# Masked cross-attention, then a routed top-two mixture of eight experts

A Trainium2 kernel in raw Bass, and a series of changes to it. Each change is traced through the code, then its result is given.

Each engine runs its own block of instructions, and only semaphores order the engines against each other. Sixteen batches pass through a software pipeline of turns: in turn b TensorE computes the head scores of batch b + 1, the transposed scores and outputs of batches b and b - 1, and the keys of batch b + 3. ScalarE makes the high halves of context, keys and attention rows and the exponentials, VectorE the maxima, keys and normalisation, Pool the low halves of context and keys, and SP stacks queries, keys, mask rows and maxima into three rings of `qs` and `ks`. All matmul results share the eight PSUM banks of `ps`, whose reuse is guarded by counts such as `vx_ready`, `an_ready` and `max_read`. After attention the tokens are normalised, routed and scattered into `sorted_x`, which is read in blocks of 256 rows by the expert steps.

## The inputs

The reference program's inputs, by name, type and shape:

~~~text
x: float32 [16, 112, 256]
ctx_1024: float32 [16, 375, 256]
mask_BxS2_ik0: int32 [16, 375]
L0_xattn_Wq: float32 [256, 256]
L0_xattn_bq: float32 [256]
L0_xattn_Wk: float32 [256, 256]
L0_xattn_bk: float32 [256]
L0_xattn_Wv: float32 [256, 256]
L0_xattn_bv: float32 [256]
L0_xattn_Wo: float32 [256, 256]
L0_xattn_bo: float32 [256]
L0_ffn_router_w: float32 [256, 8]
L0_ffn_w1: float32 [8, 256, 512]
L0_ffn_w2: float32 [8, 512, 256]
~~~

## The kernel

This version passes the check below. Parts that the changes do not touch are left out, as marked.

~~~python
from contextlib import ExitStack
import concourse.bass as bass
from concourse import mybir
F32 = mybir.dt.float32
F32R = mybir.dt.float32r
I32 = mybir.dt.int32
ALU = mybir.AluOpType
ACT = mybir.ActivationFunctionType
AX = mybir.AxisListType
P = 128
B, S, D = 16, 112, 256
C = 375
CP = C + 1
H, DK = 16, 16
E, F = 8, 512
KD = D // P
KF = F // P
KT = 3
CT = C // KT
PAIRS = H // 2
QUADS = H // 4
T = B * S
NT = T // P
GB = 4
NG = B // GB
SG = GB * S
TG = 2 * P
NTG = T // TG
TOP = 2
STEPS = T * TOP // TG + E - 1
LOOP_STEPS = (STEPS - 5) // 2
NEG = -1.0e9
NEG_HI = -1000079360.0
NEG_LO = NEG - NEG_HI
LN_EPS = 1e-5
GATE_EPS = 1e-9
PARTS = 3
HALF = H // 2
R_MASK, R_MAX, ROWS = 96, 98, 100
RINGS = 3
VC = 32
MAGIC = 0x5f3759df
BK_ST, BK_MAX, BK_KV, BK_OUT = 0, 3, 5, 7
BK_AT = BK_MAX + 1
BK_T, BK_LT, BK_L, BK_RANK, BK_Y = 6, 5, 4, 6, 4
N_FILLS = 8
class Batch:
    def __init__(self, i, off):
        self.i, self.off = i, off
        self.par, self.turn, self.n = off % 2, i + off // 2, 2 * i + off
        self.ring, self.lap = off % RINGS, off // RINGS
    def after(self, k):
        return Batch(self.i, self.off + k)
def xattn_moe_kernel(nc, x_rows, x_tiles, ctx_t, mask, wq_t, wk_t, wv_t, wo_t, bq, bk, bv, bo,
                     router_w, w1, w2, out):
    ctx = ExitStack()
    with ctx:
        def sem(name):
            return ctx.enter_context(nc.semaphore(name))
        base = (nc.sbuf_base + 63) // 64 * 64
        cursor = {"at": base, "top": base}
        def sb(name, shape, dt=F32):
            size = 4
            for n in shape[1:]:
                size *= n
            off = cursor["at"]
            cursor["at"] += (size + 63) // 64 * 64
            cursor["top"] = max(cursor["top"], cursor["at"])
            return nc.alloc_sbuf_tensor_at(name, shape, dt, offset=off)
# ... lines 70 to 88 left out
        wraw = [w_raw0[0][:, 0:2, 0:256], w_raw0[0][:, 0:2, 256:512],
                w_raw0[1][:, 0:2, :], w_raw0[1][:, 2:4, :]]
        shared = cursor["at"]
        xh = [sb(f"x_t_hi{p}", [P, KD, SG], F32R) for p in range(2)]
        xl = [sb(f"x_t_lo{p}", [P, KD, SG], F32R) for p in range(2)]
        q_end = cursor["at"]
        def expert_buffers(p):
            return (sb(f"w1_hi{p}", [P, KD, F], F32R), sb(f"w1_lo{p}", [P, KD, F], F32R),
                    sb(f"w2_hi{p}", [P, KF, D], F32R), sb(f"w2_lo{p}", [P, KF, D], F32R))
        cursor["at"] = shared
        expert_even = expert_buffers(0)
        cursor["at"] = max(q_end, cursor["at"])
        attn_start = cursor["at"]
        c_raw = [sb(f"ctx_raw{p}", [P, KD, CP]) for p in range(2)]
        ch = [sb(f"ctx_hi{p}", [P, KD, CP], F32R) for p in range(2)]
        cl = [sb(f"ctx_lo{p}", [P, KD, CP], F32R) for p in range(2)]
        keep = [sb(f"keep{p}", [P, CP]) for p in range(2)]
        m_all = sb("mask_all", [B, CP], I32)
        m_rows = sb("mask_rows", [B, 4, CP], F32R)
        masked = sb("masked", [B, CP])
        keep_all = sb("keep_all", [B, CP])
        kf = sb("k_f32", [P, KD, CP])
        kh = sb("k_hi", [P, KD, CP], F32R)
        kl = sb("k_lo", [P, KD, CP], F32R)
        ks = [sb(f"k_stack{p}", [P, HALF, CP], F32R) for p in range(RINGS - 1)]
        qs = [sb(f"q_stack{p}", [P, HALF, 2 * S], F32R) for p in range(RINGS - 1)]
        vx = [sb(f"v_wide{p}", [CT, KT, H, VC]) for p in range(2)]
        pf = [sb(f"probs{p}", [CT, KT, 4 * S]) for p in range(2)]
        ot = sb("out_t", [P, QUADS * S])
        neg_max = sb("neg_max", [S, H])
        mx_q = sb("max_cols", [S, 2, H], F32R)
        mx = sb("max_rows", [2 * H, S], F32R)
        rsum = sb("rsum", [S, H])
        ah = sb("attn_rows", [S, D])
        xr_at = cursor["at"]
        xr = sb("x_rows_sb", [S, B, D])
        qh = [sb(f"q_hi{p}", [P, KD, SG], F32R) for p in range(2)]
        ql = [sb(f"q_lo{p}", [P, KD, SG], F32R) for p in range(2)]
        qf = sb("q_f32", [P, KD, SG])
        queries_end, cursor["at"] = cursor["at"], xr_at
        ks.append(sb(f"k_stack{RINGS - 1}", [P, HALF, CP], F32R))
        qs.append(sb(f"q_stack{RINGS - 1}", [P, HALF, 2 * S], F32R))
        assert cursor["at"] <= xr_at + 4 * (B * D + KD * SG), "the last ring lies where x and the first q_hi were"
        cursor["at"] = queries_end
        cursor["at"] = attn_start
        x2 = sb("x2", [P, NT, D])
        assert cursor["at"] <= attn_start + 6 * KD * CP * 4, "x2 lies where the context's parts were"
        hf = [sb(f"h_f32{p}", [P, KF, TG]) for p in range(2)]
        hh = [sb(f"h_hi{p}", [P, KF, TG], F32R) for p in range(2)]
# ... lines 138 to 174 left out
        ps = ctx.enter_context(nc.psum_tensor("ps", [P, 8, 512], F32))
        mask_scratch = nc.dram_tensor("mask_scratch", [B, 4, CP], F32).ap()
        keep_scratch = nc.dram_tensor("keep_scratch", [B, CP], F32).ap()
        q_scratch = nc.dram_tensor("q_scratch", [KD, PARTS, P, T], F32).ap()
        sorted_x = nc.dram_tensor("sorted_x", [STEPS * TG, D], F32).ap()
        sorted_y = nc.dram_tensor("sorted_y", [STEPS * TG, D], F32).ap()
# ... lines 181 to 183 left out
        q_stacked = [sem(f"q_stacked{p}") for p in range(RINGS)]
        mx_stacked = [sem(f"mx_stacked{p}") for p in range(RINGS)]
        q_written = [sem(f"q_written{p}") for p in range(2)]
        bias_in, vo_bias_in, xr_first_in, xr_rest_in, x2_in, rw_in = (sem(n) for n in (
# ... lines 188 to 191 left out
            "wh_ready", "wl_ready", "rw_ready"))
        ch_ready, cl_ready = (sem(n) for n in ("ch_ready", "cl_ready"))
        keep_in = [sem(f"keep_in{p}") for p in range(2)]
        mask_in, mask_pad, masked_set, mask_rows_ready, mask_written = (sem(n) for n in (
            "mask_in", "mask_pad", "masked_set", "mask_rows_ready", "mask_written"))
        kproj_done, kf_ready, kh_ready, kl_ready = (sem(n) for n in (
            "kproj_done", "kf_ready", "kh_ready", "kl_ready"))
        vproj_done, vx_ready = (sem(n) for n in (
            "vproj_done", "vx_ready"))
        smax_done, max_read, max_split, maxt_done, mx_ready = (sem(n) for n in (
            "smax_done", "max_read", "max_split", "maxt_done", "mx_ready"))
        st_done, pf_ready, pv_done = (sem(n) for n in (
            "st_done", "pf_ready", "pv_done"))
        ot_ready, ott_done, rsum_ready, an_ready, at_done = (sem(n) for n in (
            "ot_ready", "ott_done", "rsum_ready", "an_ready", "at_done"))
        th_ready, tl_ready = (sem(n) for n in (
            "th_ready", "tl_ready"))
        stats_ready, mom_ready, std_ready, rstd_ready, xn_ready = (sem(n) for n in (
            "stats_ready", "mom_ready", "std_ready", "rstd_ready", "xn_ready"))
        xt_done, xh_ready, xl_ready = (sem(n) for n in (
# ... lines 212 to 236 left out
        def early(b, n):
            return isinstance(b.n, int) and b.n < n
        def has(b):
            return not isinstance(b.n, int) or 0 <= b.n < B
        def is_step(t):
            return not isinstance(t.n, int) or 0 <= t.n < STEPS
        def block_rows(rows_of, t):
            return rows_of[bass.ds(TG * t.n, TG), :].rearrange("(n p) d -> p n d", p=P)
        @block.sync
        def _(sp):
# ... lines 247 to 253 left out
            def load_keep(b):
                if not early(b, 2):
                    sp.wait_ge(kf_ready, KD * (b.n - 1))
                sp.dma_start(keep[b.par][:, :], keep_scratch[bass.ds(b.n, 1), :].to_broadcast([P, CP]))\
                    .then_inc(keep_in[b.par], 16)
            def stack_queries(b):
                if not early(b, RINGS):
                    sp.wait_ge(st_done, QUADS * (b.n - RINGS + 1))
                if b.n >= RINGS - 1:
                    sp.wait_ge(filled, N_FILLS)
                for a in range(2):
                    row = PARTS * DK * a
                    sp.dma_start(qs[b.ring][row:row + PARTS * DK, :, S * a:S * (a + 1)].bitcast(F32),
                                 q_scratch[a, :, :, S * b.n:S * (b.n + 1)]
                                 .rearrange("c (d q) n -> (c d) q n", q=HALF)).then_inc(q_stacked[b.ring], 16)
                sp.dma_start(ks[b.ring][R_MASK:ROWS, :, :].bitcast(F32),
                             mask_scratch[b.n:b.n + 1, :, :].rearrange("a p n -> p a n")
                             .to_broadcast([4, HALF, CP])).then_inc(q_stacked[b.ring], 16)
            def stack_keys(b):
                for c, src in enumerate((kh, kh, kl)):
                    if c != 1:
                        sp.wait_ge((kh_ready, kl_ready)[c // 2], b.n + 1)
                    for a in range(2):
                        row = DK * (PARTS * a + c)
                        sp.dma_start(ks[b.ring][row:row + DK, :, :].bitcast(F32), src[:, a, :].bitcast(F32))\
                            .then_inc(k_stacked[b.ring], 16)
            def stack_max(b):
                sp.wait_ge(mx_ready, b.n + 1)
                sp.dma_start(qs[b.ring][R_MAX:ROWS, :, :].bitcast(F32)
                             .rearrange("p q (a n) -> p (q a) n", a=2), mx[:, :].bitcast(F32))\
                    .then_inc(mx_stacked[b.ring], 16)
            def turn(b):
                if has(b.after(2)):
                    stack_queries(b.after(2))
                    stack_keys(b.after(2))
                if has(b.after(4)):
                    load_ctx(b.after(4))
                    load_keep(b.after(4))
                if has(b.after(1)):
                    stack_max(b.after(1))
            first = Batch(0, 0)
            def load_rows(group, done):
                sp.dma_start(xr[:, group, :], x_rows[group].rearrange("b s d -> s b d")).then_inc(done, 16)
            def load_weight(n, w):
                sp.dma_start(wraw[n], w.rearrange("k p n -> p k n")).then_inc(aw_in[n], 16)
# ... lines 299 to 305 left out
            second = first.after(1)
            sp.dma_start(m_all[:, 0:C], mask).then_inc(mask_in, 16)
            load_weight(0, wk_t)
            sp.wait_ge(zeros_set, 1)
# ... lines 310 to 315 left out
            sp.wait_ge(mask_rows_ready, 1)
            sp.dma_start(keep_scratch, keep_all[:, :]).then_inc(mask_written, 16)
            sp.dma_start(mask_scratch, m_rows[:, :, :].bitcast(F32)).then_inc(mask_written, 16)
            load_rows(slice(GB, B), xr_rest_in)
            sp.wait_ge(mask_written, 32)
# ... lines 321 to 350 left out
            sp.dma_start(sorted_x.rearrange("(n p) d -> p n d", p=P),
                         zeros[:, :].rearrange("p (a d) -> p a d", a=1).to_broadcast([P, STEPS * TG // P, D]))\
                .then_inc(zero_rows, 16)
            sp.wait_ge(table_ready, 1)
            def table(t):
                return slice(t.n, t.n + 1) if isinstance(t.n, int) else bass.ds(t.n, 1)
            def load_w(t, part, w, low_ready, arrived):
                e = sp.value_load(expert_of[0:1, table(t)], min_val=0, max_val=E - 1)
                if not early(t, 2):
                    sp.wait_ge(low_ready, t.n - 1)
                sp.dma_start(w_raw[t.par][part][:, :, :], w[bass.ds(e, 1), :, :, :].rearrange("a k p n -> p (a k) n"))\
                    .then_inc(arrived[t.par], 16)
            def load_w1(t):
                load_w(t, 0, w1, w1l_ready, w1_in)
            def load_w2(t):
                load_w(t, 1, w2, w2l_ready, w2_in)
            def load_block(t):
                if not early(t, 2):
                    sp.wait_ge(rt_done, t.n - 1)
                sp.dma_start(rows[t.par][:, :, :], block_rows(sorted_x, t))\
                    .then_inc(rows_in[t.par], 16)
            def step(t):
                if is_step(t.after(2)):
                    load_w1(t.after(2))
                    load_block(t.after(2))
                if is_step(t.after(1)):
                    load_w2(t.after(1))
# ... lines 378 to 397 left out
        def _(pool):
            pool.memset(m_all[:, C:CP], 0).then_inc(mask_pad, 1)
            for p in range(2):
                last = pool.memset(c_raw[p][:, :, C:CP], 0.0)
            last.then_inc(zeros_set, 1)
            pool.memset(eps_c[:, :], LN_EPS)
            pool.memset(ident[:, :], 0.0).then_inc(ident_set, 1)
            pool.wait_ge(ident_set, 1)
            pool.affine_select(out=ident[:, :], in_=ident[:, :], compare_op=ALU.not_equal, fill=1.0, base=0,
                               pattern=[[-1, P]], channel_multiplier=1).then_inc(ident_set, 1)
            pool.wait_ge(ident_set, 2)
            def ctx_low(b):
                pool.wait_ge(ch_ready, b.n + 1)
                pool.tensor_tensor(cl[b.par][:, :, :], c_raw[b.par][:, :, :], ch[b.par][:, :, :].bitcast(F32),
                                   ALU.subtract).then_inc(cl_ready, 1)
            def key_low(b):
                pool.wait_ge(kh_ready, b.n + 1)
                if not early(b, 1):
                    before = b.after(-1)
                    pool.wait_ge(k_stacked[before.ring], 96 * (before.lap + 1))
                pool.tensor_tensor(kl[:, :, :], kf[:, :, :], kh[:, :, :].bitcast(F32), ALU.subtract)\
                    .then_inc(kl_ready, 1)
            def mask_rows():
                pool.wait_ge(mask_in, 16)
                pool.wait_ge(mask_pad, 1)
                pool.tensor_scalar(masked[:, :], m_all[:, :], 0.0, None, ALU.is_equal).then_inc(masked_set, 1)
                pool.memset(m_rows[:, 2:4, :].bitcast(F32), 1.0)
                pool.wait_ge(masked_set, 1)
# ... lines 426 to 429 left out
            def query_low(g):
                pool.wait_ge(qh_ready, g + 1)
                if g >= 2:
                    pool.wait_ge(q_written[g % 2], 96)
                pool.tensor_tensor(ql[g % 2][:, :, :], qf[:, :, :], qh[g % 2][:, :, :].bitcast(F32), ALU.subtract)\
                    .then_inc(ql_ready, 1)
# ... lines 436 to 439 left out
            def fill(numbers):
                for n in numbers:
                    what, value = fills[n]
                    pool.memset(what.bitcast(F32), value).then_inc(filled, 1)
                    pool.wait_ge(filled, n + 1)
# ... lines 445 to 463 left out
            def turn(b):
                if has(b.after(2)):
                    key_low(b.after(2))
                if has(b.after(3)):
                    ctx_low(b.after(3))
# ... lines 469 to 478 left out
                               pattern=[[1, P]], channel_multiplier=-1).then_inc(tri_set, 1)
            pool.wait_ge(x2_in, 16)
            pool.wait_ge(vo_bias_in, 16)
            for g in range(NTG):
                pair = slice(2 * g, 2 * g + 2)
                pool.tensor_tensor(x2[:, pair, :], x2[:, pair, :],
                                   bo_b[:, :].rearrange("p (a n) -> p a n", a=1).to_broadcast([P, 2, D]),
                                   ALU.add).then_inc(xb_ready, 1)
            pool.wait_ge(placed, 1)
            pool.wait_ge(zero_rows, 16)
            for n in range(NT):
                for c in range(TOP):
                    pool.indirect_dma_start(sorted_x, bass.IndirectOffsetOnAxis(ap=place[c][:, n:n + 1], axis=0),
                                            xn2[:, n, :], None).then_inc(scattered, 16)
            def split_low(t, raw, high, low, ready, done):
                pool.wait_ge(ready, t.n + 1)
                pool.tensor_tensor(low[t.par][:, :, :], raw[:, :, :], high[t.par][:, :, :].bitcast(F32),
                                   ALU.subtract).then_inc(done, 1)
            def step(t):
                after = t.after(1)
                if is_step(after):
                    split_low(after, w_raw[after.par][0], w1h, w1l, w1h_ready, w1l_ready)
                if is_step(t):
                    split_low(t, w_raw[t.par][1], w2h, w2l, w2h_ready, w2l_ready)
# ... lines 503 to 517 left out
        def _(act):
            def attn_weight(n):
                act.wait_ge(aw_in[n], 16)
                act.copy(wh[:, n, :, :], wraw[n]).then_inc(wh_ready, 1)
            def ctx_high(b):
                act.wait_ge(ctx_in[b.par], 32 * (b.turn + 1))
                if early(b, 2):
                    act.wait_ge(zeros_set, 1)
                else:
                    act.wait_ge(vproj_done, 2 * (b.n - 1))
                act.copy(ch[b.par][:, :, :], c_raw[b.par][:, :, :]).then_inc(ch_ready, 1)
            def key_high(b):
                act.wait_ge(kf_ready, 2 * (b.n + 1))
                if not early(b, 1):
                    before = b.after(-1)
                    act.wait_ge(k_stacked[before.ring], 96 * (before.lap + 1))
                act.copy(kh[:, :, :], kf[:, :, :]).then_inc(kh_ready, 1)
            def values(b, last):
                v = vx[b.par][:, :, :, 0:DK]
                if not last:
                    if not early(b, 2):
                        act.wait_ge(pv_done, QUADS * (b.n - 1))
                    act.wait_ge(vproj_done, 2 * b.n + 1)
                    act.copy(v[:, 0:2, :, :], ps[0:CT, BK_KV, :].rearrange("p (k h d) -> p k h d", k=2, h=H))\
                        .then_inc(vx_ready, 1)
                else:
                    act.wait_ge(vproj_done, 2 * b.n + 2)
                    act.copy(v[:, 2, :, :], ps[0:CT, BK_KV + 1, 0:D].rearrange("p (h d) -> p h d", h=H))\
                        .then_inc(vx_ready, 1)
            def attn_high(b):
                act.wait_ge(at_done, b.n + 1)
                for k in range(KD):
                    act.activation(th[:, k, S * b.n:S * (b.n + 1)], ps[:, BK_AT, S * k:S * (k + 1)], ACT.Identity,
                                   bias=bv_c[:, k:k + 1]).then_inc(th_ready, 1)
            def exps(b, j):
                act.wait_ge(st_done, QUADS * b.n + j + 1)
                if not (early(b, 1) and j < 2):
                    act.wait_ge(pv_done, QUADS * b.n + j - 1)
                act.activation(pf[j % 2][:, :, :], ps[0:CT, BK_ST:BK_ST + KT, 0:4 * S], ACT.Exp).then_inc(pf_ready, 1)
            def out_copy(b):
                act.wait_ge(pv_done, QUADS * (b.n + 1))
                if not early(b, 1):
                    act.wait_ge(ott_done, b.n)
                act.copy(ot[:, :], ps[:, BK_OUT, 0:QUADS * S]).then_inc(ot_ready, 1)
# ... lines 562 to 568 left out
            def x_high(g):
                act.wait_ge(xt_done, g + 1)
                if g >= 2:
                    act.wait_ge(qproj_done, 2 * (g - 1))
                act.copy(xh[g % 2][:, :, :], ps[:, 0:2, 0:SG]).then_inc(xh_ready, 1)
            def q_high(g):
                act.wait_ge(qf_ready, 2 * (g + 1))
                if g >= 2:
                    act.wait_ge(q_written[g % 2], 96)
                act.copy(qh[g % 2][:, :, :], qf[:, :, :]).then_inc(qh_ready, 1)
# ... lines 579 to 591 left out
            x_high(1)
            values(first, False)
            values(first, True)
            x_std(2)
            key_high(second)
# ... lines 597 to 600 left out
            x_high(3)
            ctx_high(first.after(2))
            q_high(3)
            key_high(first.after(2))
            attn_weight(3)
            act.wait_ge(rw_in, 16)
            act.copy(rwh[:, :, :], rw_raw[:, :, :]).then_inc(rw_ready, 1)
            def turn(b):
                after, before = b.after(1), b.after(-1)
                if has(b.after(2)) and b.n:
                    key_high(b.after(2))
                if has(b):
                    exps(b, 0)
                if has(after):
                    values(after, False)
                if has(before):
                    out_copy(before)
                if has(b):
                    exps(b, 1)
                if has(after):
                    values(after, True)
                if has(b.after(3)):
                    ctx_high(b.after(3))
                if has(b):
                    exps(b, 2)
                if has(before):
                    attn_high(before)
                if has(b):
                    exps(b, 3)
            for b in range(B + 1):
                turn(Batch(0, b))
            def flat_high(g):
                act.wait_ge(ft_done, g + 1)
                if g >= 2:
                    act.wait_ge(route_done, g - 1)
                act.copy(fh[g % 2][:, :, :], ps[:, BK_T + g % 2, :].rearrange("p (k n) -> p k n", k=KD))\
                    .then_inc(fh_ready, 1)
            def rows_high(t):
                act.wait_ge(rt_done, t.n + 1)
                if not early(t, 2):
                    act.wait_ge(h_done, t.n - 1)
                act.copy(fh[t.par][:, :, :], ps[:, BK_T + t.par, :].rearrange("p (k n) -> p k n", k=KD))\
                    .then_inc(rh_ready, 1)
            def w1_high(t):
                act.wait_ge(w1_in[t.par], 16 * (t.turn + 1))
                if not early(t, 2):
                    act.wait_ge(h_done, t.n - 1)
                act.copy(w1h[t.par][:, :, :], w_raw[t.par][0][:, :, :]).then_inc(w1h_ready, 1)
# ... lines 649 to 656 left out
            def write_block(t):
                act.wait_ge(y_copied, t.n + 1)
                act.dma_start(block_rows(sorted_y, t), yo[t.par][:, :, :]).then_inc(y_written[t.par], 16)
# ... lines 660 to 668 left out
            def copy_logits_t(g):
                act.wait_ge(route_done, g + 1)
                if g >= 2:
                    act.wait_ge(logits_done, g - 1)
                act.copy(logits_t[g % 2][:, :], ps[0:E, BK_LT, 0:TG]).then_inc(lt_ready, 1)
# ... lines 674 to 688 left out
        def _(dve):
            def attn_weight_low(n):
                dve.wait_ge(wh_ready, n + 1)
                dve.tensor_tensor(wl[:, n, :, :], wraw[n], wh[:, n, :, :].bitcast(F32), ALU.subtract)\
                    .then_inc(wl_ready, 1)
            def keys(b, t):
                if t == 0:
                    dve.wait_ge(keep_in[b.par], 16 * (b.turn + 1))
                    if not early(b, 1):
                        dve.wait_ge(kl_ready, b.n)
                dve.wait_ge(kproj_done, 2 * b.n + t + 1)
                dve.scalar_tensor_tensor(out=kf[:, t, :], in0=ps[:, BK_KV + t, 0:CP], scalar=bk_c[:, t:t + 1],
                                         in1=keep[b.par][:, :], op0=ALU.add, op1=ALU.mult).then_inc(kf_ready, 1)
            def attn_low(b):
                dve.wait_ge(th_ready, KD * (b.n + 1))
                for k in range(KD):
                    col = slice(S * b.n, S * (b.n + 1))
                    dve.scalar_tensor_tensor(out=tl[:, k, col], in0=ps[:, BK_AT, S * k:S * (k + 1)],
                                             scalar=bv_c[:, k:k + 1], in1=th[:, k, col].bitcast(F32),
                                             op0=ALU.add, op1=ALU.subtract).then_inc(tl_ready, 1)
            def maxima(b, turns):
                for s in turns:
                    dve.wait_ge(smax_done, H * b.n + s + 1)
                    if s == 0 and not early(b, 1):
                        dve.wait_ge(max_split, 2 * b.n)
                    dve.tensor_reduce(neg_max[:, s:s + 1], ps[0:S, BK_MAX + s % 2, 0:CP], AX.X, ALU.max,
                                      negate=True).then_inc(max_read, 1)
            def split_max(b):
                dve.wait_ge(max_read, H * (b.n + 1))
                if not early(b, 1):
                    dve.wait_ge(maxt_done, b.n)
                dve.tensor_copy(mx_q[:, 0, :], neg_max[:, :]).then_inc(max_split, 1)
                dve.wait_ge(max_split, 2 * b.n + 1)
                dve.tensor_tensor(mx_q[:, 1, :], neg_max[:, :], mx_q[:, 0, :].bitcast(F32), ALU.subtract)\
                    .then_inc(max_split, 1)
            def max_rows(b):
                dve.wait_ge(maxt_done, b.n + 1)
                if not early(b, 1):
                    before = b.after(-1)
                    dve.wait_ge(mx_stacked[before.ring], 16 * (before.lap + 1))
                dve.tensor_copy(mx[:, :], ps[0:2 * H, BK_MAX, 0:S]).then_inc(mx_ready, 1)
            def normalise(b):
                dve.wait_ge(ott_done, b.n + 1)
                o = ps[0:S, BK_KV + 1, :].rearrange("p (q a d) -> p q a d", q=HALF, a=2)
                r = rsum[:, :].rearrange("p (q a) -> p q a", a=2)
                dve.reciprocal(r, o[:, :, :, DK]).then_inc(rsum_ready, 1)
                dve.wait_ge(rsum_ready, b.n + 1)
                if not early(b, 1):
                    dve.wait_ge(at_done, b.n)
                dve.tensor_tensor(ah[:, :].rearrange("p (a q d) -> p q a d", a=2, q=HALF), o[:, :, :, 0:DK],
                                  rsum[:, :].rearrange("p (q a b) -> p q a b", a=2, b=1)
                                  .to_broadcast([S, HALF, 2, DK]), ALU.mult).then_inc(an_ready, 1)
# ... lines 741 to 752 left out
            def normalise_x(g):
# ... lines 754 to 757 left out
                for b in range(GB * g, GB * (g + 1)):
                    dve.tensor_scalar(xr[:, b, :], xr[:, b, :], moments[0:S, b, 0:1], rstd[0:S, b:b + 1],
                                      ALU.subtract, ALU.mult).then_inc(xn_ready, 1)
            def x_low(g):
                dve.wait_ge(xh_ready, g + 1)
                dve.tensor_tensor(xl[g % 2][:, :, :], ps[:, 0:2, 0:SG], xh[g % 2][:, :, :].bitcast(F32),
                                  ALU.subtract).then_inc(xl_ready, 1)
            def queries(g):
                for t in range(KD):
                    dve.wait_ge(qproj_done, 2 * g + t + 1)
                    if g and t == 0:
                        dve.wait_ge(ql_ready, g)
                    dve.tensor_scalar(qf[:, t, :], ps[:, (2, BK_OUT)[t], 0:SG], bq_c[:, t:t + 1], DK ** -0.5,
                                      ALU.add, ALU.mult).then_inc(qf_ready, 1)
# ... lines 772 to 776 left out
            keys(first, 0)
            keys(first, 1)
            attn_weight_low(1)
            x_low(0)
# ... lines 781 to 786 left out
            normalise_x(2)
            keys(second, 0)
            keys(second, 1)
            queries(1)
            x_low(2)
            maxima(first, range(0, 8))
            x_stats(3)
            normalise_x(3)
            queries(2)
            x_low(3)
            queries(3)
            maxima(first, range(8, H))
            split_max(first)
            max_rows(first)
            keys(third, 0)
            keys(third, 1)
            attn_weight_low(3)
            dve.wait_ge(rw_ready, 1)
            dve.tensor_tensor(rwl[:, :, :], rw_raw[:, :, :], rwh[:, :, :].bitcast(F32), ALU.subtract)\
                .then_inc(rw_ready, 1)
            def turn(b):
                after, before = b.after(1), b.after(-1)
                if has(after):
                    maxima(after, range(H))
                    split_max(after)
                if has(before):
                    normalise(before)
                if has(after):
                    max_rows(after)
                if has(b.after(3)):
                    keys(b.after(3), 0)
                if has(before):
                    attn_low(before)
                if has(b.after(3)):
                    keys(b.after(3), 1)
            for b in range(B + 1):
                turn(Batch(0, b))
            n_steps = [0]
            def step(ins):
                n_steps[0] += 1
                ins.then_inc(chain_step, 1)
                dve.wait_ge(chain_step, n_steps[0])
# ... lines 829 to 857 left out
            def normalise_rows(g):
                for n in (2 * g, 2 * g + 1):
                    last = dve.tensor_scalar(xn2[:, n, :], x2[:, n, :], mo2[:, n, 0:1], nw[1][:, n:n + 1],
                                             ALU.subtract, ALU.mult)
                last.then_inc(xn2_ready, 1)
            def flat_low(g):
                dve.wait_ge(fh_ready, g + 1)
                dve.tensor_tensor(fl[g % 2][:, :, :], ps[:, BK_T + g % 2, :].rearrange("p (k n) -> p k n", k=KD),
                                  fh[g % 2][:, :, :].bitcast(F32), ALU.subtract).then_inc(fl_ready, 1)
            logits, shifted, expd, picked, rest, t0, t1, second, cw = gates
            c0, c1, c2, c3 = gcol
            def wide2(col):
                return col[:, :].rearrange("p (n a) -> p n a", a=1).to_broadcast([P, NT, E])
            def first_of(src, col, dst):
                step(dve.tensor_tensor(t0[:, :, :], src, wide2(col), ALU.is_equal))
                step(dve.tensor_tensor(t1[:, :, :], t0[:, :, :], pos[:, :, :], ALU.mult))
                step(dve.tensor_reduce(c1[:, :], t1[:, :, :], AX.X, ALU.max))
                step(dve.tensor_tensor(dst, t1[:, :, :], wide2(c1), ALU.is_equal))
# ... lines 876 to 931 left out
            def rows_low(t):
                dve.wait_ge(rh_ready, t.n + 1)
                dve.tensor_tensor(fl[t.par][:, :, :], ps[:, BK_T + t.par, :].rearrange("p (k n) -> p k n", k=KD),
                                  fh[t.par][:, :, :].bitcast(F32), ALU.subtract).then_inc(rl_ready, 1)
            def w2_high(t):
                dve.wait_ge(w2_in[t.par], 16 * (t.turn + 1))
                if not early(t, 2):
                    dve.wait_ge(y_done, t.n - 1)
                dve.tensor_copy(w2h[t.par][:, :, :], w_raw[t.par][1][:, :, :]).then_inc(w2h_ready, 1)
            def h_low(t):
                dve.wait_ge(hh_ready, t.n + 1)
                dve.tensor_tensor(hl[t.par][:, :, :], hf[t.par][:, :, :], hh[t.par][:, :, :].bitcast(F32),
                                  ALU.subtract).then_inc(hl_ready, 1)
            def copy_y(t):
                dve.wait_ge(y_done, t.n + 1)
# ... lines 947 to 996 left out
                for c in range(TOP):
                    last = dve.scalar_tensor_tensor(out=x2[:, n, :], in0=chosen[c][:, n, :],
                                                    scalar=weight[c][:, n:n + 1], in1=x2[:, n, :],
                                                    op0=ALU.mult, op1=ALU.add)
                    if c + 1 < TOP:
                        step(last)
                last.then_inc(token_done, 1)
        @block.tensor
        def _(pe):
            def product(o, terms):
                for n, (lhs, rhs) in enumerate(terms):
                    last = pe.matmul(o, lhs, rhs, start=n == 0, stop=n == len(terms) - 1)
                return last
            def project_keys(b, t):
                if t == 0:
                    pe.wait_ge(ch_ready, b.n + 1)
                    pe.wait_ge(cl_ready, b.n + 1)
                    if early(b, 4):
                        if b.n:
                            pe.wait_ge(*{1: (vx_ready, 2), 2: (kf_ready, 4), 3: (vx_ready, 4)}[b.n])
                    else:
                        pe.wait_ge(vx_ready, 2 * (b.n - 1))
                elif not early(b, 4):
                    pe.wait_ge(an_ready, b.n - 3)
                m = slice(t * P, (t + 1) * P)
                product(ps[:, BK_KV + t, 0:CP],
                        [(w[:, 0, k, m], c[b.par][:, k, :]) for k in range(KD)
                         for w, c in ((wh, ch), (wl, ch), (wh, cl))]).then_inc(kproj_done, 1)
            def project_values(b, k3):
                if k3 == 0:
                    if early(b, 1):
                        pe.wait_ge(kf_ready, 2)
                    elif has(b.after(1)):
                        pe.wait_ge(kf_ready, 2 * (b.n + 2))
                    else:
                        pe.wait_ge(an_ready, b.n - 2)
                m = slice(k3 * CT, (k3 + 1) * CT)
                last = product(ps[0:CT, BK_KV + k3 // 2, D * (k3 % 2):D * (k3 % 2) + D],
                               [(c[b.par][:, k, m], w[:, 2, k, :]) for k in range(KD)
                                for w, c in ((wh, ch), (wh, cl), (wl, ch))])
                if k3 != 0:
                    last.then_inc(vproj_done, 1)
            def head_scores(b, turns):
                for s in turns:
                    if s == 0:
                        pe.wait_ge(q_stacked[b.ring], 48 * (b.lap + 1))
                        pe.wait_ge(k_stacked[b.ring], 96 * (b.lap + 1))
                    if s >= 2:
                        pe.wait_ge(max_read, H * b.n + s - 1)
                    elif s == 0 and not early(b, 1):
                        pe.wait_ge(mx_ready, b.n)
                    elif s == 1 and not early(b, 3):
                        pe.wait_ge(tl_ready, KD * (b.n - 2))
                    a, q = s % 2, s // 2
                    pe.matmul(ps[0:S, BK_MAX + a, 0:CP], qs[b.ring][0:R_MAX, q, S * a:S * (a + 1)],
                              ks[b.ring][0:R_MAX, q, :], start=True, stop=True).then_inc(smax_done, 1)
            def max_transpose(b):
                pe.wait_ge(max_split, 2 * (b.n + 1))
                pe.transpose(ps[0:2 * H, BK_MAX, 0:S], mx_q[:, :, :].rearrange("p r h -> p (r h)").bitcast(F32),
                             ident[0:S, 0:S]).then_inc(maxt_done, 1)
            def quad_scores(b, j):
                if j == 0:
                    pe.wait_ge(mx_stacked[b.ring], 16 * (b.lap + 1))
                if not (early(b, 1) and j < 1):
                    pe.wait_ge(pf_ready, QUADS * b.n + j)
                for k3 in range(KT):
                    for q in range(2):
                        last = pe.matmul(ps[0:CT, BK_ST + k3, 2 * S * q:2 * S * (q + 1)],
                                         ks[b.ring][0:ROWS, 2 * j + q, k3 * CT:(k3 + 1) * CT],
                                         qs[b.ring][0:ROWS, 2 * j + q, :], start=True, stop=True)
                last.then_inc(st_done, 1)
            def quad_outputs(b, j):
# ... lines 1069 to 1078 left out
                last.then_inc(pv_done, 1)
            def out_transpose(b):
                pe.wait_ge(ot_ready, b.n + 1)
                if has(b.after(2)):
                    pe.wait_ge(vx_ready, 2 * (b.n + 3))
                else:
                    pe.wait_ge(an_ready, b.n)
                for j in range(QUADS):
                    last = pe.transpose(ps[0:S, BK_KV + 1, P * j:P * (j + 1)], ot[:, S * j:S * (j + 1)], ident[:, :])
                last.then_inc(ott_done, 1)
            def attn_transpose(b):
                pe.wait_ge(an_ready, b.n + 1)
                if not has(b.after(2)):
                    pe.wait_ge(tl_ready, KD * b.n)
                for k in range(KD):
                    last = pe.transpose(ps[:, BK_AT, S * k:S * (k + 1)], ah[:, k * P:(k + 1) * P], ident[0:S, 0:S])
                last.then_inc(at_done, 1)
            def turn(b):
                after, before = b.after(1), b.after(-1)
                def heads(*numbers):
                    if has(after):
                        head_scores(after, numbers)
                def scores(j):
                    if has(b):
                        quad_scores(b, j)
                def outputs(of, j):
                    if has(of):
                        quad_outputs(of, j)
                def values(k3):
                    if has(after):
                        project_values(after, k3)
                heads(0, 1)
                values(0)
                heads(2)
                outputs(before, 2)
                heads(3, 4)
                scores(0)
                heads(5)
                values(1)
                heads(6)
                outputs(before, 3)
                heads(7, 8)
                scores(1)
                heads(9)
                values(2)
                heads(10)
                outputs(b, 0)
                heads(11, 12)
                scores(2)
                heads(13)
                if has(before):
                    out_transpose(before)
                heads(14, 15)
                outputs(b, 1)
                if has(after):
                    max_transpose(after)
                if has(b.after(3)):
                    project_keys(b.after(3), 0)
                if has(before):
                    attn_transpose(before)
                scores(3)
                if has(b.after(3)):
                    project_keys(b.after(3), 1)
            first = Batch(0, 0)
            def x_transpose(g):
                pe.wait_ge(xn_ready, GB * (g + 1))
                if g == 0:
                    pe.wait_ge(ident_set, 2)
                else:
                    pe.wait_ge(xl_ready, g)
                for k in range(KD):
                    for b in range(GB):
                        last = pe.transpose(ps[:, k, S * b:S * (b + 1)], xr[:, GB * g + b, k * P:(k + 1) * P],
                                            ident[0:S, 0:S])
                last.then_inc(xt_done, 1)
            def project_queries(g):
                pe.wait_ge(wl_ready, 2)
                pe.wait_ge(xl_ready, g + 1)
                for t in range(KD):
                    if g >= 1:
                        pe.wait_ge(qf_ready, 2 * g - 1 + t)
                    m = slice(t * P, (t + 1) * P)
                    product(ps[:, (2, BK_OUT)[t], 0:SG],
                            [(w[:, 1, k, m], x[g % 2][:, k, :]) for k in range(KD)
                             for w, x in ((wh, xh), (wl, xh), (wh, xl))]).then_inc(qproj_done, 1)
            pe.wait_ge(wl_ready, 1)
            for t in range(KD):
# ... lines 1166 to 1289 left out
def kernel(x, ctx_1024, mask_BxS2_ik0, L0_xattn_Wq, L0_xattn_bq, L0_xattn_Wk, L0_xattn_bk, L0_xattn_Wv,
# ... lines 1291 to 1294 left out
    def halves(w):
        return np.ascontiguousarray(np.asarray(w)).reshape(KD, P, -1)
    def by_dim(w):
        w = np.asarray(w)
        return np.ascontiguousarray(w.reshape(w.shape[0], KD, HALF, DK).swapaxes(2, 3)).reshape(w.shape)
    def columns(v):
        return np.ascontiguousarray(v.reshape(KD, P).T)
# ... lines 1302 to 1320 left out
    args = [nc.dram_tensor(n, a.shape, mybir.dt.from_np(a.dtype), kind="ExternalInput").ap()
            for n, a in arrays.items()]
    args.append(nc.dram_tensor("out", (NT, P, D), F32, kind="ExternalOutput").ap())
# ... lines 1324 to 1327 left out
~~~

## The check

Each version is built for the chip and then run in the instruction-level simulator with its race detector on. The run must end, and the outputs must be finite and agree with the reference within bounds. A version can fail by a data race (a PSUM bank conflict among them), a semaphore race, a deadlock, NaN or inf, wrong values, a read of memory that it has not written, or a refusal by the build. The simulator fills memory that was never written with NaN and refuses most reads of bytes that still belong to an earlier tile.

## Change 1, to the kernel above

~~~diff
--- before.py
+++ after.py
@@ -103,21 +103,24 @@
         ch = [sb(f"ctx_hi{p}", [P, KD, CP], F32R) for p in range(2)]
         cl = [sb(f"ctx_lo{p}", [P, KD, CP], F32R) for p in range(2)]
         keep = [sb(f"keep{p}", [P, CP]) for p in range(2)]
-        m_all = sb("mask_all", [B, CP], I32)
-        m_rows = sb("mask_rows", [B, 4, CP], F32R)
-        masked = sb("masked", [B, CP])
-        keep_all = sb("keep_all", [B, CP])
         kf = sb("k_f32", [P, KD, CP])
         kh = sb("k_hi", [P, KD, CP], F32R)
         kl = sb("k_lo", [P, KD, CP], F32R)
         ks = [sb(f"k_stack{p}", [P, HALF, CP], F32R) for p in range(RINGS - 1)]
         qs = [sb(f"q_stack{p}", [P, HALF, 2 * S], F32R) for p in range(RINGS - 1)]
         vx = [sb(f"v_wide{p}", [CT, KT, H, VC]) for p in range(2)]
+        pf_at = cursor["at"]
         pf = [sb(f"probs{p}", [CT, KT, 4 * S]) for p in range(2)]
+        pf_end, cursor["at"] = cursor["at"], pf_at
+        m_all = sb("mask_all", [B, CP], I32)
+        keep_all = sb("keep_all", [B, CP])
+        m_rows = sb("mask_rows", [B, 4, CP], F32R)
+        masked = sb("masked", [B, CP])
+        assert cursor["at"] <= pf_end, "the masks lie where the probabilities come"
+        cursor["at"] = pf_end
         ot = sb("out_t", [P, QUADS * S])
         neg_max = sb("neg_max", [S, H])
-        mx_q = sb("max_cols", [S, 2, H], F32R)
-        mx = sb("max_rows", [2 * H, S], F32R)
+        mx = sb("max_rows", [H, 2, S], F32R)
         rsum = sb("rsum", [S, H])
         ah = sb("attn_rows", [S, D])
         xr_at = cursor["at"]
@@ -278,10 +281,11 @@
                         sp.dma_start(ks[b.ring][row:row + DK, :, :].bitcast(F32), src[:, a, :].bitcast(F32))\
                             .then_inc(k_stacked[b.ring], 16)
             def stack_max(b):
-                sp.wait_ge(mx_ready, b.n + 1)
-                sp.dma_start(qs[b.ring][R_MAX:ROWS, :, :].bitcast(F32)
-                             .rearrange("p q (a n) -> p (q a) n", a=2), mx[:, :].bitcast(F32))\
-                    .then_inc(mx_stacked[b.ring], 16)
+                for r in range(2):
+                    sp.wait_ge(mx_ready, 2 * b.n + r + 1)
+                    sp.dma_start(qs[b.ring][R_MAX + r:R_MAX + r + 1, :, :].bitcast(F32)
+                                 .rearrange("p q (a n) -> p (q a) n", a=2), mx[:, r, :].bitcast(F32))\
+                        .then_inc(mx_stacked[b.ring], 16)
             def turn(b):
                 if has(b.after(2)):
                     stack_queries(b.after(2))
@@ -710,23 +714,18 @@
                 for s in turns:
                     dve.wait_ge(smax_done, H * b.n + s + 1)
                     if s == 0 and not early(b, 1):
-                        dve.wait_ge(max_split, 2 * b.n)
+                        dve.wait_ge(maxt_done, b.n)
                     dve.tensor_reduce(neg_max[:, s:s + 1], ps[0:S, BK_MAX + s % 2, 0:CP], AX.X, ALU.max,
                                       negate=True).then_inc(max_read, 1)
-            def split_max(b):
-                dve.wait_ge(max_read, H * (b.n + 1))
-                if not early(b, 1):
-                    dve.wait_ge(maxt_done, b.n)
-                dve.tensor_copy(mx_q[:, 0, :], neg_max[:, :]).then_inc(max_split, 1)
-                dve.wait_ge(max_split, 2 * b.n + 1)
-                dve.tensor_tensor(mx_q[:, 1, :], neg_max[:, :], mx_q[:, 0, :].bitcast(F32), ALU.subtract)\
-                    .then_inc(max_split, 1)
             def max_rows(b):
                 dve.wait_ge(maxt_done, b.n + 1)
                 if not early(b, 1):
                     before = b.after(-1)
-                    dve.wait_ge(mx_stacked[before.ring], 16 * (before.lap + 1))
-                dve.tensor_copy(mx[:, :], ps[0:2 * H, BK_MAX, 0:S]).then_inc(mx_ready, 1)
+                    dve.wait_ge(mx_stacked[before.ring], 32 * (before.lap + 1))
+                dve.tensor_copy(mx[:, 0, :], ps[0:H, BK_MAX, 0:S]).then_inc(mx_ready, 1)
+                dve.wait_ge(mx_ready, 2 * b.n + 1)
+                dve.tensor_tensor(mx[:, 1, :], ps[0:H, BK_MAX, 0:S], mx[:, 0, :].bitcast(F32), ALU.subtract)\
+                    .then_inc(mx_ready, 1)
             def normalise(b):
                 dve.wait_ge(ott_done, b.n + 1)
                 o = ps[0:S, BK_KV + 1, :].rearrange("p (q a d) -> p q a d", q=HALF, a=2)
@@ -796,7 +795,6 @@
             x_low(3)
             queries(3)
             maxima(first, range(8, H))
-            split_max(first)
             max_rows(first)
             keys(third, 0)
             keys(third, 1)
@@ -808,7 +806,6 @@
                 after, before = b.after(1), b.after(-1)
                 if has(after):
                     maxima(after, range(H))
-                    split_max(after)
                 if has(before):
                     normalise(before)
                 if has(after):
@@ -1044,19 +1041,18 @@
                     if s >= 2:
                         pe.wait_ge(max_read, H * b.n + s - 1)
                     elif s == 0 and not early(b, 1):
-                        pe.wait_ge(mx_ready, b.n)
+                        pe.wait_ge(mx_ready, 2 * b.n)
                     elif s == 1 and not early(b, 3):
                         pe.wait_ge(tl_ready, KD * (b.n - 2))
                     a, q = s % 2, s // 2
                     pe.matmul(ps[0:S, BK_MAX + a, 0:CP], qs[b.ring][0:R_MAX, q, S * a:S * (a + 1)],
                               ks[b.ring][0:R_MAX, q, :], start=True, stop=True).then_inc(smax_done, 1)
             def max_transpose(b):
-                pe.wait_ge(max_split, 2 * (b.n + 1))
-                pe.transpose(ps[0:2 * H, BK_MAX, 0:S], mx_q[:, :, :].rearrange("p r h -> p (r h)").bitcast(F32),
-                             ident[0:S, 0:S]).then_inc(maxt_done, 1)
+                pe.wait_ge(max_read, H * (b.n + 1))
+                pe.transpose(ps[0:H, BK_MAX, 0:S], neg_max[:, :], ident[0:S, 0:S]).then_inc(maxt_done, 1)
             def quad_scores(b, j):
                 if j == 0:
-                    pe.wait_ge(mx_stacked[b.ring], 16 * (b.lap + 1))
+                    pe.wait_ge(mx_stacked[b.ring], 32 * (b.lap + 1))
                 if not (early(b, 1) and j < 1):
                     pe.wait_ge(pf_ready, QUADS * b.n + j)
                 for k3 in range(KT):
~~~

The mask buffers move into the bytes of `pf`, and `neg_max` is transposed directly, with the high and low split made afterwards in `mx` and stacked by two DMAs. Two things are to be checked: whether every access to the mask buffers ends before `exps` first writes `pf`, and whether all waits on `mx_ready` and `mx_stacked` match two increments per batch.

The two tiles of `pf` take 3 * 448 * 4 = 5376 bytes each, 10752 together. `m_all`, `keep_all` and `masked` take 1536 padded bytes each and `m_rows` 6016, in all 10624, so the assertion holds. SP waits for `mask_rows_ready`, two DMAs read out `keep_all` and `m_rows`, and `mask_written` is awaited at 32. `m_all` and `masked` are earlier stages of that data. The copies feed the scores: `mask_scratch` fills rows of `ks` under `q_stacked`, and `keep_scratch` enters `kf` through `keep_in`. `exps` waits for `st_done`, raised by matmuls over those stacks, so the masks are finished with before `pf` is written.

`max_rows` raises `mx_ready` twice, ending batch b at 2 * b.n + 2. `stack_max` waits for `2 * b.n + r + 1`, and `head_scores` for `2 * b.n`, both steps of the batch before. Two DMAs add 32 to `mx_stacked[b.ring]` per lap, the multiple that `quad_scores` and `max_rows` await. `maxima` overwrites `neg_max` only after `maxt_done`.

Verdict: it passes the check.

Result: the version passed the check.

## Change 2, to the kernel above

~~~diff
--- before.py
+++ after.py
@@ -485,7 +485,6 @@
                                    bo_b[:, :].rearrange("p (a n) -> p a n", a=1).to_broadcast([P, 2, D]),
                                    ALU.add).then_inc(xb_ready, 1)
             pool.wait_ge(placed, 1)
-            pool.wait_ge(zero_rows, 16)
             for n in range(NT):
                 for c in range(TOP):
                     pool.indirect_dma_start(sorted_x, bass.IndirectOffsetOnAxis(ap=place[c][:, n:n + 1], axis=0),
~~~

The GpSimd wait on `zero_rows` that stood before the indirect DMAs scattering `xn2` into `sorted_x` is removed. Two things are to be checked: whether the zero fill of `sorted_x` is complete before the first `indirect_dma_start` writes there, and whether every row that `load_block` reads holds its scattered token, or zero where no token was placed.

The zero fill is one DMA that SP issues over all STEPS * TG = 21 * 256 = 5376 rows of `sorted_x`, and its completion adds 16 to `zero_rows`. The scatter is NT * TOP = 14 * 2 = 28 indirect DMAs that Pool issues into the same tensor. The wait that now stands directly ahead of them is `pool.wait_ge(placed, 1)`, which is not the semaphore that the fill raises. The Trainium skill's page "DMA: Bandwidth & Descriptors" states that neither a shared engine nor a queue orders two DMAs, and that the issuer must wait for the earlier one's semaphore. Pool does not, so the first `indirect_dma_start` writes rows of `sorted_x` that the fill may still be writing.

`load_block` reads 256 rows per step. Of the 5376 rows 3584 take a token and 1792 stay zero. Where the fill's write of a row lands after the scatter's, a token is replaced by zeros and its expert works on an empty row. Two unordered writes to one row are a data race.

Verdict: it fails with a data race.

Result: the version failed with a data race.

~~~text
RaceCondition: Single-core race (core 0)
WRITE(sorted_x) without proper synchronization with prior op WRITE(sorted_x) that updates zero_rows to 16, but this WRITE only waited on zero_rows >= 0. Both are SDMA packets (numbered per (queue, engine) ring, over the whole run, in the order their producers registered them): prior is packets on HWDGE queue of SP (qSPDynamicHW) engines 0,1,2,3,4,5,6,7,8,9,10,11,12,13,14,15 (#247 on engine 0); current is packet #0 on SWDGE queue 0 (qPoolDynamic) engine 0: different DMA queues, and nothing but a waited semaphore orders packets across queues. Remedy: wait the earlier DMA's semaphore before issui [cut]
[cut]
~~~

## Change 3, on top of change 1

~~~diff
--- before.py
+++ after.py
@@ -201,8 +201,8 @@
             "kproj_done", "kf_ready", "kh_ready", "kl_ready"))
         vproj_done, vx_ready = (sem(n) for n in (
             "vproj_done", "vx_ready"))
-        smax_done, max_read, max_split, maxt_done, mx_ready = (sem(n) for n in (
-            "smax_done", "max_read", "max_split", "maxt_done", "mx_ready"))
+        smax_done, max_read, maxt_done, mx_ready = (sem(n) for n in (
+            "smax_done", "max_read", "maxt_done", "mx_ready"))
         st_done, pf_ready, pv_done = (sem(n) for n in (
             "st_done", "pf_ready", "pv_done"))
         ot_ready, ott_done, rsum_ready, an_ready, at_done = (sem(n) for n in (
@@ -613,18 +613,16 @@
                 after, before = b.after(1), b.after(-1)
                 if has(b.after(2)) and b.n:
                     key_high(b.after(2))
-                if has(b):
-                    exps(b, 0)
                 if has(after):
                     values(after, False)
+                    values(after, True)
+                if has(b.after(3)):
+                    ctx_high(b.after(3))
                 if has(before):
                     out_copy(before)
                 if has(b):
+                    exps(b, 0)
                     exps(b, 1)
-                if has(after):
-                    values(after, True)
-                if has(b.after(3)):
-                    ctx_high(b.after(3))
                 if has(b):
                     exps(b, 2)
                 if has(before):
@@ -805,10 +803,11 @@
             def turn(b):
                 after, before = b.after(1), b.after(-1)
                 if has(after):
-                    maxima(after, range(H))
+                    maxima(after, range(10))
                 if has(before):
                     normalise(before)
                 if has(after):
+                    maxima(after, range(10, H))
                     max_rows(after)
                 if has(b.after(3)):
                     keys(b.after(3), 0)
@@ -1000,12 +999,12 @@
                 last.then_inc(token_done, 1)
         @block.tensor
         def _(pe):
-            def product(o, terms):
+            def product(o, terms, first=True, final=True):
                 for n, (lhs, rhs) in enumerate(terms):
-                    last = pe.matmul(o, lhs, rhs, start=n == 0, stop=n == len(terms) - 1)
+                    last = pe.matmul(o, lhs, rhs, start=first and n == 0, stop=final and n == len(terms) - 1)
                 return last
-            def project_keys(b, t):
-                if t == 0:
+            def project_keys(b, t, parts=(0, 1)):
+                if t == 0 and 0 in parts:
                     pe.wait_ge(ch_ready, b.n + 1)
                     pe.wait_ge(cl_ready, b.n + 1)
                     if early(b, 4):
@@ -1013,12 +1012,15 @@
                             pe.wait_ge(*{1: (vx_ready, 2), 2: (kf_ready, 4), 3: (vx_ready, 4)}[b.n])
                     else:
                         pe.wait_ge(vx_ready, 2 * (b.n - 1))
-                elif not early(b, 4):
+                elif 0 in parts and not early(b, 4):
                     pe.wait_ge(an_ready, b.n - 3)
                 m = slice(t * P, (t + 1) * P)
-                product(ps[:, BK_KV + t, 0:CP],
-                        [(w[:, 0, k, m], c[b.par][:, k, :]) for k in range(KD)
-                         for w, c in ((wh, ch), (wl, ch), (wh, cl))]).then_inc(kproj_done, 1)
+                for k in parts:
+                    last = product(ps[:, BK_KV + t, 0:CP],
+                                   [(w[:, 0, k, m], c[b.par][:, k, :]) for w, c in ((wh, ch), (wl, ch), (wh, cl))],
+                                   first=k == 0, final=k == KD - 1)
+                if KD - 1 in parts:
+                    last.then_inc(kproj_done, 1)
             def project_values(b, k3):
                 if k3 == 0:
                     if early(b, 1):
@@ -1103,38 +1105,44 @@
                 def values(k3):
                     if has(after):
                         project_values(after, k3)
-                heads(0, 1)
+                def keys(t, part):
+                    if has(b.after(3)):
+                        project_keys(b.after(3), t, (part,))
+                heads(0)
                 values(0)
+                heads(1)
+                values(1)
                 heads(2)
+                values(2)
+                heads(3)
                 outputs(before, 2)
-                heads(3, 4)
+                heads(4)
+                outputs(before, 3)
+                heads(5)
                 scores(0)
-                heads(5)
-                values(1)
                 heads(6)
-                outputs(before, 3)
-                heads(7, 8)
+                if has(before):
+                    out_transpose(before)
+                heads(7)
+                keys(0, 0)
+                heads(8)
+                keys(0, 1)
+                heads(9)
                 scores(1)
-                heads(9)
-                values(2)
                 heads(10)
                 outputs(b, 0)
-                heads(11, 12)
+                heads(11)
+                keys(1, 0)
+                heads(12)
                 scores(2)
-                heads(13)
-                if has(before):
-                    out_transpose(before)
-                heads(14, 15)
+                heads(13, 14, 15)
                 outputs(b, 1)
                 if has(after):
                     max_transpose(after)
-                if has(b.after(3)):
-                    project_keys(b.after(3), 0)
                 if has(before):
                     attn_transpose(before)
+                keys(1, 1)
                 scores(3)
-                if has(b.after(3)):
-                    project_keys(b.after(3), 1)
             first = Batch(0, 0)
             def x_transpose(g):
                 pe.wait_ge(xn_ready, GB * (g + 1))
~~~

The turns of three engines are reordered, with `project_keys` issued in halves and both `values` calls and `ctx_high` placed ahead of `out_copy` and `exps` on ScalarE. Two things are to be checked: whether the waits of the new TensorE and ScalarE orders form no cycle, and whether each `BK_KV` bank is free of readers and other writers while its split key group is open.

In turn b both `values` calls, `ctx_high` and `out_copy` on ScalarE ask TensorE for `vproj_done` up to 2 * b.n + 4 and `pv_done` at 4 * b.n. `values(1)`, `values(2)` and `outputs(before, 3)` supply these ahead of `scores(0)`. Only later does TensorE wait for this turn's `ot_ready` in `out_transpose` and `ch_ready` in `keys(0, 0)`. After that `exps(b, j)` follows `scores(j)`, and `scores(j + 1)` follows `exps(b, j)`. VectorE's ten maxima carry the heads through turn 11, and `out_transpose`, which `normalise` needs, follows `heads(6)`. `attn_high(before)`, ahead of `exps(b, 3)`, needs `attn_transpose(before)`, which stands ahead of `scores(3)`. No cycle forms.

Bank 5 is open only across `heads(8)`, which writes bank 3. Bank 6 is open across work in banks 0 to 4 and 7. `vx_ready` at 2 * b.n + 4 shows that `values` has read both; `an_ready` at b.n covers `normalise(before)` where one exists. VectorE's `keys` waits for `kproj_done`, raised with part 1. The Trainium skill's page "PSUM — Partial Sum Buffer" limits what `start` clears to its own bank, so other groups leave the partial sums alone.

Verdict: it passes the check.

Result: the version passed the check.
